# Multi-head graph attention layer with residual and layer normalisation

A Trainium2 kernel in raw Bass, and a series of changes to it. Each change is traced through the code, then its result is given.

The kernel handles eight graphs of 1500 nodes, each in three destination stages of twelve source tiles, and splits the projections into three bf16 parts for the score matmuls. For each pair of heads TensorE writes scores into one of three two-bank `z` buffers, VectorE applies ReLU and mask, TensorE adds the scores again in `lift`, and ScalarE writes the exponentials into one of four `probs` slots. `values` accumulates each group into the single-bank `numer`, which `numer_out` copies to `o_sb` for the transposes, residual, layer normalisation and store. GpSimd builds masks, the splits of every batch but the first, and centred rows, while the sync engine issues loads, mask transposes and stores. Counting semaphores with targets of the form `at(b, per, n)` order the engines, and `misc_full` and `misc_free` pass the shared `misc` bank from round to round.

## The inputs

The reference program's inputs, by name, type and shape:

~~~text
x: float32 [8, 1500, 64]
adj: float32 [8, 1500, 1500]
L0_gnn_kernel: float32 [4, 64, 16]
L0_gnn_attention_kernel: float32 [4, 64, 16]
L0_gnn_attention_kernel_2: float32 [4, 64, 16]
L0_gnn_bias: float32 [1, 1, 4, 16]
~~~

## The kernel

This version passes the check below.

~~~python
from contextlib import ExitStack
import concourse.bass as bass
from concourse import mybir
F32 = mybir.dt.float32
BF16 = mybir.dt.bfloat16
I16 = mybir.dt.int16
I32 = mybir.dt.int32
ALU = mybir.AluOpType
ACT = mybir.ActivationFunctionType
AX_X = mybir.AxisListType.X
P = 128
B, N, F, H, D = 8, 1500, 64, 4, 16
NT = 12
NPAD = NT * P
TAIL = N - (NT - 1) * P
SJ = 4
NS = NT // SJ
W = SJ * P
WIDTH = (W, W, N - 2 * W)
HF = H * D
OW = 32
PAIRS = 2
SV = NT * PAIRS
VB = NS * SV
GB = NS * NT
BUFS = 3
PROBS = 4
BIG = 2.0 ** 100
GAIN = 4.0
LOW = 0.05
EPS = 1e-5
EDGE_BITS, NO_EDGE_BITS = 16512.0, -4992.0
FLOOR = 2.0 ** -40
SELF_PART = (0, 0, 1, 1, 0, 2)
OTHER_PART = (0, 1, 0, 1, 2, 0)
KR = D * len(SELF_PART)
SAFE = 60.0
ROOT_STEPS = 3
ROOT = 3 + 3 * ROOT_STEPS
NEWTON = NS + ROOT - 1
SPLITS = 6 * NS
MAXIMA = NT * H
PARTS = 7
CONSTS = 5
STACK_DMAS = 2 * len(SELF_PART)
TAIL_CUT = 80
EDGE_INCS = (16 * NS, 16 * NS, 16 * NS, 16 * (NS + 1))
TURNS = 16 * SJ
XT_ROUNDS = 2
PROJ_ROUNDS = XT_ROUNDS + NS
VALS_ROUNDS = PROJ_ROUNDS + 2
PREP_ROUNDS = VALS_ROUNDS + 2
ROUNDS = PREP_ROUNDS + NS
VALUES_LAG = 2
PREP_AT = [16, 20, 35, 37, 39, 41, 43, 58, 62]
OUT_AT = 5
NUMER_AT = 3
FINISH_AT = (None, 7, 8, 9, 10, 11, 12, 13, 21)
ROOT_AT = 22
_USES = [n for _, n in sorted([(v, n) for n, v in enumerate(PREP_AT)]
                              + [(SV * k + OUT_AT, -1 - k) for k in range(NS)])]
PREP_PLACE = [1 + _USES.index(k) for k in range(PREP_ROUNDS)]
OUT_PLACE = [1 + _USES.index(-1 - k) for k in range(NS)]
OUT_PLACE_LAST = [1, 2, 3]
def gat_layer(nc, x, adj, w_feat, w_self, w_other, bias, out):
    with ExitStack() as ctx:
        def sb(name, shape, dt):
            return ctx.enter_context(nc.sbuf_tensor(name, shape, dt))
        def sem(name):
            return ctx.enter_context(nc.semaphore(name))
        w_proj = sb("w_proj", [F, 2 * HF], F32)
        w_val = sb("w_val", [F, HF], F32)
        bias_rep = sb("bias_rep", [P, HF], F32)
        ident = sb("ident", [P, P], F32)
        head_sum = sb("head_sum", [P, OW], F32)
        x_sb = [sb(f"x_sb{p}", [P, NT, F], F32) for p in range(2)]
        xT = sb("xT", [F, NPAD], F32)
        proj = sb("proj", [P, NPAD], F32)
        rest = sb("rest", [P, NPAD], F32)
        parts = [sb(f"part{k}", [P, NPAD], BF16) for k in range(3)]
        self_st = [sb(f"self_st{p}", [KR + 3, H, NPAD], BF16) for p in range(2)]
        other_st = [sb(f"other_st{p}", [KR, H, NPAD], BF16) for p in range(2)]
        vals = [sb(f"vals{p}", [P, NT, H, OW], F32) for p in range(2)]
        edges = [sb(f"edges{j}", [P, N], F32) for j in range(SJ)]
        mask = [sb(f"mask{j}", [P, NPAD], BF16) for j in range(SJ)]
        maskT = [sb(f"maskT{k}", [P, NT, W], BF16) for k in range(2)]
        probs = sb("probs", [P, PROBS, H, W], F32)
        o_sb = sb("o_sb", [P, W], F32)
        den = sb("den", [P, SJ * H], F32)
        rden = sb("rden", [P, SJ * H], F32)
        ob = sb("ob", [P, SJ, HF], F32)
        yb = sb("yb", [P, SJ, HF], F32)
        sq = sb("sq", [P, SJ, HF], F32)
        mean = sb("mean", [P, SJ], F32)
        cent = [sb(f"cent{p}", [P, NT, HF], F32) for p in range(2)]
        var = sb("var", [P, NT], F32)
        rstd = sb("rstd", [P, NT], F32)
        nwt = sb("nwt", [P, NT], F32)
        norm = sb("norm", [P, P], F32)
        flag_f = sb("flag_f", [P, 2 * H + 4], F32)
        safe = [sb(f"safe{p}", [1, 1], I32) for p in range(2)]
        row_max = sb("row_max", [P, P], F32)
        row_tmp = sb("row_tmp", [P, P], F32)
        max_part = [sb(f"max_part{k}", [MAXIMA, P], BF16) for k in range(3)]
        shift_w = sb("shift_w", [KR + 3, P], BF16)
        parts_dram = nc.dram_tensor("parts_dram", (3, P, NPAD), BF16).ap()
        z = ctx.enter_context(nc.psum_tensor("z", [P, 2 * BUFS, 512], F32))
        numer = ctx.enter_context(nc.psum_tensor("numer", [P, 512], F32))
        misc = ctx.enter_context(nc.psum_tensor("misc", [P, 512], F32))
        weights_in = sem("weights_in")
        x_in = sem("x_in")
        edges_in = [sem(f"edges_in{j}") for j in range(SJ)]
        consts = sem("consts")
        misc_full = sem("misc_full")
        misc_free = sem("misc_free")
        splits = sem("splits")
        stacks_in = sem("stacks_in")
        mask_made = sem("mask_made")
        mask_in = sem("mask_in")
        scored = sem("scored")
        masked = sem("masked")
        lifted = sem("lifted")
        expd = sem("expd")
        pv_done = sem("pv_done")
        numer_free = sem("numer_free")
        resid = sem("resid")
        squared = sem("squared")
        epi = sem("epi")
        mean_ready = sem("mean_ready")
        centered = sem("centered")
        newton = sem("newton")
        rstd_ready = sem("rstd_ready")
        normed = sem("normed")
        pads = sem("pads")
        x_pads = sem("x_pads")
        mask_pads = sem("mask_pads")
        ident_ready = sem("ident_ready")
        vals_init = sem("vals_init")
        parts_out = sem("parts_out")
        flag = sem("flag")
        safe_ready = sem("safe_ready")
        big_adj_in = sem("big_adj_in")
        big_scored = sem("big_scored")
        big_read = sem("big_read")
        big_max = sem("big_max")
        big_turned = sem("big_turned")
        big_parts = sem("big_parts")
        shift_in = sem("shift_in")
        gate = sem("gate")
        stored = [sem(f"stored{p}") for p in range(2)]
        block = ctx.enter_context(nc.Block())
        def at(b, per, n):
            return b * per + n
        def use(b, n):
            return b * ROUNDS + (PREP_ROUNDS - 1 + n)
        def batches(eng, batch):
            batch(0, 0, first=True)
            with eng.Fori(0, B // 2 - 1) as i:
                batch(2 * i + 1, 1)
                batch(2 * i + 2, 0)
            batch(B - 1, 1, last=True)
        @block.sync
        def _(sp):
            def load_x(b, buf):
                sp.dma_start(x_sb[buf][:, 0:NT - 1, :],
                             x[b, 0:(NT - 1) * P, :].rearrange("(j p) f -> p j f", p=P)).then_inc(x_in, 16)
                sp.dma_start(x_sb[buf][0:TAIL, NT - 1, :], x[b, (NT - 1) * P:N, :]).then_inc(x_in, 16)
            def load_edges(b, st, j):
                r0 = (st * SJ + j) * P
                if r0 + P <= N:
                    sp.dma_start(edges[j][:, :], adj[b, r0:r0 + P, :]).then_inc(edges_in[j], 16)
                else:
                    sp.dma_start(edges[j][0:TAIL_CUT, :], adj[b, r0:r0 + TAIL_CUT, :]).then_inc(edges_in[j], 16)
                    sp.dma_start(edges[j][TAIL_CUT:TAIL, :], adj[b, r0 + TAIL_CUT:N, :]).then_inc(edges_in[j], 16)
            def turn(par, st, j):
                rows = P if (st % NS * SJ + j + 1) * P <= N else 96
                sp.dma_start_transpose(maskT[(par + st) % 2][:, :, j * P:j * P + rows],
                                       mask[j][0:rows, :]).then_inc(mask_in, 16)
            def stack(buf, k, done, written):
                sp.wait_ge(splits, done + (NS, 4 * NS, 6 * NS)[k])
                sp.dma_start(parts_dram[k, :, :], parts[k][:, :]).then_inc(parts_out, 16)
                sp.wait_ge(parts_out, written + 16 * (k + 1))
                for g in range(len(SELF_PART)):
                    rows = slice(g * D, (g + 1) * D)
                    if SELF_PART[g] == k:
                        sp.dma_start(self_st[buf][rows, :, :],
                                     parts_dram[k, 0:HF, :].rearrange("(h d) n -> d h n", h=H)).then_inc(stacks_in, 16)
                    if OTHER_PART[g] == k:
                        sp.dma_start(other_st[buf][rows, :, :],
                                     parts_dram[k, HF:2 * HF, :].rearrange("(h d) n -> d h n", h=H)
                                     ).then_inc(stacks_in, 16)
            sp.sem_inc(stored[0], 32)
            sp.sem_inc(stored[1], 32)
            sp.wait_ge(x_pads, 2)
            load_x(0, 0)
            sp.dma_start(w_proj[:, 0:HF].rearrange("f (h d) -> f h d", h=H),
                         w_self.rearrange("h f d -> f h d")).then_inc(weights_in, 16)
            sp.dma_start(w_proj[:, HF:2 * HF].rearrange("f (h d) -> f h d", h=H),
                         w_other.rearrange("h f d -> f h d")).then_inc(weights_in, 16)
            sp.dma_start(w_val[:, :].rearrange("f (h d) -> f h d", h=H),
                         w_feat.rearrange("h f d -> f h d")).then_inc(weights_in, 16)
            sp.dma_start(bias_rep[:, :],
                         bias.rearrange("a b h d -> (a b) (h d)").broadcast_to([P, HF])).then_inc(weights_in, 16)
            for j in range(SJ):
                load_edges(0, 0, j)
            for k in range(3):
                stack(0, k, 0, 0)
            for j in range(SJ):
                sp.wait_ge(mask_made, j + 1)
                turn(0, 0, j)
                load_edges(0, 1, j)
            def large_scores(b, par):
                with sp.Fori(0, NT - 1) as t:
                    sp.wait_ge(big_read, at(b, MAXIMA, 2) + t * H)
                    sp.dma_start(rest[:, 0:N], adj[b, bass.ts(t, P), :]).then_inc(big_adj_in, 16)
                sp.wait_ge(big_read, at(b, MAXIMA, 2 + (NT - 1) * H))
                sp.dma_start(rest[0:TAIL, 0:N], adj[b, (NT - 1) * P:N, :]).then_inc(big_adj_in, 16)
                sp.wait_ge(big_parts, at(b, PARTS, PARTS))
                for k in range(3):
                    sp.dma_start(self_st[par][KR + k:KR + k + 1, :, :].rearrange("p h (j n) -> p (h j) n", n=P),
                                 max_part[k][:, :]).then_inc(shift_in, 16)
            def store(b, par):
                sp.wait_ge(normed, at(b, 1, 2))
                sp.sem_inc(gate, 1)
                sp.dma_start(out[b, 0:(NT - 1) * P, :].rearrange("(j p) f -> p j f", p=P),
                             cent[par][:, 0:NT - 1, :]).then_inc(stored[par], 16)
                sp.dma_start(out[b, (NT - 1) * P:N, :], cent[par][0:TAIL, NT - 1, :]).then_inc(stored[par], 16)
            def batch(b, par, first=False, last=False):
                sp.wait_ge(safe_ready, at(b, 1, 1))
                sp.sem_inc(gate, 1)
                small = sp.value_load(safe[par][0:1, 0:1], min_val=0, max_val=1)
                with sp.If(small == 0):
                    large_scores(b, par)
                with sp.Else():
                    sp.sem_inc(big_adj_in, 16 * NT)
                    sp.sem_inc(shift_in, 16 * 3)
                for st in range(NS):
                    if not (last and st == NS - 1):
                        for j in range(SJ):
                            if j == 0:
                                sp.wait_ge(masked, at(b, VB, st * SV))
                                sp.sem_inc(gate, 1)
                            sp.wait_ge(mask_made, at(b, NT, (st + 1) * SJ + j + 1))
                            sp.sem_inc(gate, 1)
                            turn(par, st + 1, j)
                            if st + 2 < NS:
                                load_edges(b, st + 2, j)
                            elif not last:
                                load_edges(b + 1, st + 2 - NS, j)
                    if st == 0 and not last:
                        sp.wait_ge(resid, at(b, NS, 1))
                        sp.sem_inc(gate, 1)
                        load_x(b + 1, 1 - par)
                    if st == 1 and not last:
                        for k in range(3):
                            stack(1 - par, k, at(b, SPLITS, SPLITS), at(b, 48, 48))
                if not first:
                    store(b - 1, 1 - par)
                if last:
                    store(b, par)
            batches(sp, batch)
            for p in range(2):
                sp.wait_ge(stored[p], 32 * (B // 2) + 32)
        @block.gpsimd
        def _(pool):
            pool.sem_inc(normed, 1)
            pool.memset(ident[:, :], 0.0).then_inc(consts, 1)
            pool.wait_ge(consts, 1)
            pool.affine_select(out=ident[:, :], in_=ident[:, :], compare_op=ALU.not_equal, fill=1.0, base=0,
                               pattern=[[-1, P]], channel_multiplier=1).then_inc(ident_ready, 1)
            for j in range(SJ):
                pool.memset(mask[j][:, N:NPAD].bitcast(I16), NO_EDGE_BITS).then_inc(mask_pads, 1)
            def make_mask(b, st, j):
                i = st * SJ + j
                rows = P if (i % NT + 1) * P <= N else TAIL
                per = EDGE_INCS[j]
                pool.wait_ge(edges_in[j], at(b, per, per + 16 if st == NS else
                                             per if st == NS - 1 else 16 * (st + 1)))
                if i >= SJ:
                    pool.wait_ge(mask_in, at(b, NS * TURNS, st * TURNS))
                pool.sem_inc(gate, 1)
                pool.tensor_scalar(mask[j][0:rows, 0:N].bitcast(I16), edges[j][0:rows, :],
                                   EDGE_BITS - NO_EDGE_BITS, NO_EDGE_BITS, ALU.mult, ALU.add).then_inc(mask_made, 1)
            pool.wait_ge(mask_pads, SJ)
            for j in range(SJ):
                make_mask(0, 0, j)
            pool.memset(head_sum[:, :], 1.0).then_inc(consts, 1)
            pool.wait_ge(consts, 2)
            pool.affine_select(out=head_sum[:, :], in_=head_sum[:, :], compare_op=ALU.is_ge, fill=0.0, base=0,
                               pattern=[[-D, OW]], channel_multiplier=1).then_inc(consts, 1)
            pool.wait_ge(consts, 3)
            pool.affine_select(out=head_sum[:, :], in_=head_sum[:, :], compare_op=ALU.is_ge, fill=0.0, base=D - 1,
                               pattern=[[D, OW]], channel_multiplier=-1).then_inc(consts, 1)
            pool.memset(shift_w[:, :], 1.0).then_inc(consts, 1)
            def split(k, n):
                cols = slice((k % NS) * W, (k % NS + 1) * W)
                step = k // NS
                if k >= NS:
                    pool.wait_ge(splits, n + k - NS + 1)
                if step in (0, 3, 5):
                    src, dst = ((proj, parts[0]), None, None, (rest, parts[1]), None, (rest, parts[2]))[step]
                    pool.sem_inc(gate, 1)
                    pool.tensor_scalar(dst[:, cols], src[:, cols], 1.0, 0.0, ALU.mult, ALU.add).then_inc(splits, 1)
                elif step == 1:
                    pool.tensor_tensor(rest[:, cols], proj[:, cols], parts[0][:, cols],
                                       ALU.subtract).then_inc(splits, 1)
                elif step == 4:
                    pool.tensor_tensor(rest[:, cols], rest[:, cols], parts[1][:, cols],
                                       ALU.subtract).then_inc(splits, 1)
                else:
                    pool.tensor_tensor(proj[:, cols], proj[:, cols], proj[:, cols], ALU.mult).then_inc(splits, 1)
            def center(b, par, st):
                buf = par if st >= 0 else 1 - par
                rows = cent[buf][:, st % NS * SJ:(st % NS + 1) * SJ, :]
                pool.wait_ge(mean_ready, at(b, NS, st + 1))
                if st == 0:
                    pool.wait_ge(stored[par], (b - par) * 16 + 32)
                pool.tensor_tensor(rows, yb[:, :, :], mean[:, :].unsqueeze(2).broadcast_to([P, SJ, HF]),
                                   ALU.subtract).then_inc(centered, 1)
                pool.wait_ge(centered, at(b, NS, st + 1))
                pool.tensor_tensor(sq[:, :, :], rows, rows, ALU.mult).then_inc(squared, 1)
            def scale_rows(b, par):
                pool.wait_ge(rstd_ready, at(b, 1, 1))
                pool.tensor_tensor(cent[par][:, :, :], cent[par][:, :, :],
                                   rstd[:, :].unsqueeze(2).broadcast_to([P, NT, HF]), ALU.mult).then_inc(normed, 1)
            def batch(b, par, first=False, last=False):
                for st in range(NS):
                    if not (last and st == NS - 1):
                        for j in range(SJ):
                            make_mask(b, st + 1, j)
                    if st == 0:
                        if not first:
                            center(b, par, -1)
                    elif st == 1:
                        if not last:
                            pool.wait_ge(parts_out, at(b, 48, 48))
                            for k in range(SPLITS):
                                if k < NS:
                                    pool.wait_ge(misc_free, use(b, PREP_PLACE[XT_ROUNDS + k]) + 1)
                                if k == 2 * NS:
                                    center(b, par, 0)
                                split(k, at(b, SPLITS, SPLITS))
                        else:
                            center(b, par, 0)
                    else:
                        if not first:
                            scale_rows(b - 1, 1 - par)
                        center(b, par, 1)
            batches(pool, batch)
            center(B, 0, -1)
            scale_rows(B - 1, 1)
        @block.tensor
        def _(pe):
            def xT_round(buf, r, n):
                pe.wait_ge(misc_free, n)
                for k in range(3):
                    j = 6 * r + 2 * k
                    m = nc.tensor.transpose(misc[:, k * P:(k + 1) * P],
                                            x_sb[buf][:, j:j + 2, :].rearrange("p j f -> p (j f)"), ident[:, :])
                m.then_inc(misc_full, 1)
            def proj_round(r, n):
                pe.wait_ge(misc_free, n)
                nc.tensor.matmul(misc[:, 0:W], w_proj[:, :], xT[:, r * W:(r + 1) * W],
                                 start=True, stop=True).then_inc(misc_full, 1)
            def vals_round(r, n):
                pe.wait_ge(misc_free, n)
                for c in range(8 * r, min(8 * r + 8, NT)):
                    m = nc.tensor.matmul(misc[:, (c - 8 * r) * HF:(c - 8 * r + 1) * HF], xT[:, c * P:(c + 1) * P],
                                         w_val[:, :], start=True, stop=True)
                m.then_inc(misc_full, 1)
            def norms_round(r, n, split_done):
                pe.wait_ge(misc_free, n)
                if r == 0:
                    pe.wait_ge(splits, split_done - 3 * NS)
                    for k in range(NS):
                        m = nc.tensor.matmul(misc[k * OW:(k + 1) * OW, 0:W], head_sum[:, :],
                                             proj[:, k * W:(k + 1) * W], start=True, stop=True,
                                             skip_group_check=True)
                else:
                    m = nc.tensor.transpose(misc[:, 0:P], norm[:, :], ident[:, :])
                m.then_inc(misc_full, 1)
            def prep_round(buf, r, n, split_done):
                if r < XT_ROUNDS:
                    xT_round(buf, r, n)
                elif r < PROJ_ROUNDS:
                    proj_round(r - XT_ROUNDS, n)
                elif r < VALS_ROUNDS:
                    vals_round(r - PROJ_ROUNDS, n)
                else:
                    norms_round(r - VALS_ROUNDS, n, split_done)
            def out_round(n):
                pe.wait_ge(misc_free, n)
                for j in range(SJ):
                    m = nc.tensor.transpose(misc[:, j * P:(j + 1) * P], o_sb[:, j * P:(j + 1) * P], ident[:, :])
                m.then_inc(misc_full, 1)
            pe.wait_ge(ident_ready, 1)
            pe.wait_ge(x_in, 32)
            for r in range(PREP_ROUNDS):
                if r == XT_ROUNDS:
                    pe.wait_ge(weights_in, 64)
                if r == VALS_ROUNDS:
                    pe.wait_ge(consts, CONSTS)
                    pe.wait_ge(pads, 3)
                prep_round(0, r, r + 1, SPLITS)
            def scores(v, par, i, start):
                st, c, h = v // SV, v // PAIRS % NT, v % PAIRS * 2 + i
                return nc.tensor.matmul(z[:, v % BUFS * 2 + i, 0:WIDTH[st]], other_st[par][0:KR, h, c * P:(c + 1) * P],
                                        self_st[par][0:KR, h, st * W:st * W + WIDTH[st]], start=start, stop=not start,
                                        skip_group_check=True)
            def score(v, b, par):
                pe.wait_ge(expd, at(b, VB, v + 1))
                scores(v, par, 0, True)
                scores(v, par, 1, True).then_inc(scored, 1)
            def lift(v, b, par, large):
                pe.wait_ge(masked, at(b, VB, v + 1))
                for i in range(2):
                    m = scores(v, par, i, False)
                    if large:
                        st, h = v // SV, v % PAIRS * 2 + i
                        m = nc.tensor.matmul(z[:, v % BUFS * 2 + i, 0:WIDTH[st]], shift_w[KR:KR + 3, :],
                                             self_st[par][KR:KR + 3, h, st * W:st * W + WIDTH[st]],
                                             start=False, stop=True, skip_group_check=True)
                m.then_inc(lifted, 1)
            def values(g, b, par):
                st, c = g // NT, g % NT
                pe.wait_ge(expd, at(b, VB, PAIRS * (g + 1) + BUFS))
                if c == 0:
                    pe.wait_ge(numer_free, at(b, NS, st + 1))
                for h in range(H):
                    m = nc.tensor.matmul(numer[h * OW:(h + 1) * OW, 0:WIDTH[st]], vals[par][:, c, h, :],
                                         probs[:, g % PROBS, h, 0:WIDTH[st]], start=c == 0, stop=c == NT - 1,
                                         skip_group_check=True)
                m.then_inc(pv_done, 1)
            def large_tile(b, par, t, t_read):
                for h in range(H):
                    pe.wait_ge(big_read, at(b, MAXIMA, h + 1) + t_read)
                    for k in range(NS):
                        m = nc.tensor.matmul(z[:, 3 * (h % 2) + k, 0:W],
                                             self_st[par][0:KR, h, bass.ts(t, P)],
                                             other_st[par][0:KR, h, k * W:(k + 1) * W], start=True, stop=True,
                                             skip_group_check=True)
                    m.then_inc(big_scored, 1)
            def large_scores(b, par):
                pe.wait_ge(expd, at(b, VB, BUFS))
                pe.sem_inc(gate, 1)
                with pe.Fori(0, NT) as t:
                    large_tile(b, par, t, t * H)
                pe.wait_ge(big_parts, at(b, PARTS, 3))
                nc.tensor.transpose(z[:, 0, 0:P], row_max[:, :], ident[:, :]).then_inc(big_turned, 1)
                pe.wait_ge(big_parts, at(b, PARTS, PARTS))
            def pairs(b, par, first, last, large):
                for v in range(VB):
                    score(v, b, par)
                    if v == 1 and not first:
                        values(GB - 1, b - 1, 1 - par)
                    if v >= 1:
                        lift(v - 1, b, par, large)
                    g = v // PAIRS - VALUES_LAG
                    if v % PAIRS == 0 and g >= 0:
                        values(g, b, par)
                    if v in PREP_AT and not last:
                        n = PREP_AT.index(v)
                        if n == 0:
                            pe.wait_ge(x_in, at(b, 32, 64))
                        prep_round(1 - par, n, use(b, PREP_PLACE[n]), at(b, SPLITS, 2 * SPLITS))
                    if v % SV == OUT_AT and not (first and v == OUT_AT):
                        k = v // SV
                        pe.wait_ge(numer_free, at(b, NS, k + 1))
                        out_round(use(b, (OUT_PLACE_LAST if last else OUT_PLACE)[k]))
                values(GB - 2, b, par)
                lift(VB - 1, b, par, large)
            def batch(b, par, first=False, last=False):
                pe.wait_ge(stacks_in, at(b, 16 * STACK_DMAS, 16 * STACK_DMAS))
                pe.wait_ge(safe_ready, at(b, 1, 1))
                pe.sem_inc(gate, 1)
                small = pe.value_load(safe[par][0:1, 0:1], min_val=0, max_val=1)
                with pe.If(small == 0):
                    large_scores(b, par)
                    pe.wait_ge(shift_in, at(b, 16 * 3, 16 * 3))
                    pairs(b, par, first, last, large=True)
                with pe.Else():
                    pe.sem_inc(big_scored, MAXIMA)
                    pe.sem_inc(big_turned, 1)
                    pairs(b, par, first, last, large=False)
            batches(pe, batch)
            values(GB - 1, B - 1, 1)
            pe.wait_ge(numer_free, at(B, NS, 1))
            out_round(use(B - 1, NS + 1))
        @block.scalar
        def _(act):
            act.sem_inc(expd, BUFS)
            act.sem_inc(misc_free, 1)
            act.sem_inc(numer_free, 1)
            def take(buf, r, n):
                act.wait_ge(misc_full, n)
                if r < XT_ROUNDS:
                    for k in range(2):
                        m = nc.scalar.copy(
                            xT[:, 6 * P * r:6 * P * (r + 1)].rearrange("f (j k n) -> f j k n", k=2, n=P)[:, :, k, :],
                            misc[k * F:(k + 1) * F, 0:3 * P].rearrange("f (j n) -> f j n", n=P))
                    m.then_inc(misc_free, 1)
                elif r < PROJ_ROUNDS:
                    s0 = (r - XT_ROUNDS) * W
                    nc.scalar.copy(proj[:, s0:s0 + W], misc[:, 0:W]).then_inc(misc_free, 1)
                else:
                    c0 = 8 * (r - PROJ_ROUNDS)
                    c1 = min(c0 + 8, NT)
                    nc.scalar.copy(vals[buf][:, c0:c1, :, 0:D],
                                   misc[:, 0:(c1 - c0) * HF].rearrange("p (c h d) -> p c h d", c=c1 - c0, h=H)
                                   ).then_inc(misc_free, 1)
            def numer_out(b, st):
                act.wait_ge(pv_done, at(b, GB, (st + 1) * NT + PROBS))
                nc.scalar.copy(o_sb[:, :], numer[:, 0:W]).then_inc(numer_free, 1)
            for r in range(VALS_ROUNDS):
                if r == PROJ_ROUNDS:
                    act.wait_ge(vals_init, 4)
                take(0, r, r + 1)
            def batch(b, par, first=False, last=False):
                for v in range(VB):
                    st, g = v // SV, v // PAIRS
                    act.wait_ge(lifted, at(b, VB, v + 1))
                    if v % PAIRS == 0:
                        act.wait_ge(pv_done, at(b, GB, g + 1))
                    nc.scalar.activation(probs[:, g % PROBS, v % PAIRS * 2:v % PAIRS * 2 + 2, 0:WIDTH[st]],
                                         z[:, v % BUFS * 2:v % BUFS * 2 + 2, 0:WIDTH[st]], ACT.Exp, scale=LOW
                                         ).then_inc(expd, 1)
                    if v % SV == NUMER_AT - 2 and not (first and st == 0):
                        numer_out(b, st - 1)
                    if v + 1 in PREP_AT[:VALS_ROUNDS] and not last:
                        n = PREP_AT.index(v + 1)
                        take(1 - par, n, use(b, PREP_PLACE[n]))
            batches(act, batch)
            numer_out(B, -1)
        @block.vector
        def _(dve):
            dve.sem_inc(resid, 1)
            dve.sem_inc(big_read, 2)
            dve.sem_inc(pv_done, PROBS)
            for p in range(2):
                dve.memset(x_sb[p][64:P, NT - 1, :], 0.0).then_inc(x_pads, 1)
            for p in range(2):
                dve.memset(vals[p][:, :, :, :], 0.0).then_inc(vals_init, 1)
                dve.wait_ge(vals_init, 2 * p + 1)
                dve.memset(vals[p][:, :, :, D:D + 1], 1.0).then_inc(vals_init, 1)
            for m in (norm, row_max, row_tmp):
                dve.memset(m[:, :], 0.0).then_inc(pads, 1)
            def split(k):
                cols = slice((k % NS) * W, (k % NS + 1) * W)
                step = k // NS
                if k >= NS:
                    dve.wait_ge(splits, k - NS + 1)
                if step in (0, 3, 5):
                    src, dst = ((proj, parts[0]), None, None, (rest, parts[1]), None, (rest, parts[2]))[step]
                    if step == 0:
                        dve.wait_ge(misc_free, XT_ROUNDS + k + 2)
                    nc.vector.tensor_copy(dst[:, cols], src[:, cols]).then_inc(splits, 1)
                elif step == 1:
                    nc.vector.tensor_tensor(rest[:, cols], proj[:, cols], parts[0][:, cols],
                                            ALU.subtract).then_inc(splits, 1)
                elif step == 4:
                    nc.vector.tensor_tensor(rest[:, cols], rest[:, cols], parts[1][:, cols],
                                            ALU.subtract).then_inc(splits, 1)
                else:
                    nc.vector.tensor_tensor(proj[:, cols], proj[:, cols], proj[:, cols], ALU.mult).then_inc(splits, 1)
            def norms(buf, r, n, flags):
                dve.wait_ge(misc_full, n)
                if r == 0:
                    nc.vector.reduce_max(norm[0:NS * OW, 0:1], misc[0:NS * OW, 0:W], axis=AX_X).then_inc(misc_free, 1)
                else:
                    nc.vector.reduce_max(flag_f[0:1, 0:2 * H],
                                         misc[0:1, 0:NS * OW].rearrange("p (k c) -> p c k", c=OW)[:, 0:2 * H, :],
                                         axis=AX_X).then_inc(misc_free, 1)
                    dve.wait_ge(misc_free, n + 1)
                    nc.vector.reduce_max(flag_f[0:1, 2 * H:2 * H + 2],
                                         flag_f[0:1, 0:2 * H].rearrange("p (k h) -> p k h", h=H),
                                         axis=AX_X).then_inc(flag, 1)
                    dve.wait_ge(flag, flags + 1)
                    nc.vector.tensor_tensor(flag_f[0:1, 2 * H + 2:2 * H + 3], flag_f[0:1, 2 * H:2 * H + 1],
                                            flag_f[0:1, 2 * H + 1:2 * H + 2], ALU.mult).then_inc(flag, 1)
                    dve.wait_ge(flag, flags + 2)
                    nc.vector.tensor_scalar(flag_f[0:1, 2 * H + 3:2 * H + 4], flag_f[0:1, 2 * H + 2:2 * H + 3],
                                            1.0 / 16, SAFE * SAFE, ALU.mult, ALU.is_le).then_inc(flag, 1)
                    dve.wait_ge(flag, flags + 3)
                    nc.vector.tensor_copy(safe[buf][0:1, 0:1], flag_f[0:1, 2 * H + 3:2 * H + 4]).then_inc(safe_ready, 1)
            def large_tile(b, t, rows, steps, adj_in):
                dve.wait_ge(big_adj_in, at(b, 16 * NT, 16) + adj_in)
                nc.vector.tensor_scalar(rest[0:rows, 0:N], rest[0:rows, 0:N], -1.0, BIG,
                                        ALU.add, ALU.mult).then_inc(big_max, 1)
                for h in range(H):
                    dve.wait_ge(big_max, at(b, MAXIMA + NT, h + 1) + steps * (H + 1))
                    dve.wait_ge(big_scored, at(b, MAXIMA, h + 1) + steps * H)
                    for k in range(NS):
                        m = nc.vector.tensor_tensor(proj[0:rows, k * W:k * W + WIDTH[k]],
                                                    z[0:rows, 3 * (h % 2) + k, 0:WIDTH[k]],
                                                    rest[0:rows, k * W:k * W + WIDTH[k]], ALU.add)
                    m.then_inc(big_read, 1)
                    dve.wait_ge(big_read, at(b, MAXIMA, h + 3) + steps * H)
                    nc.vector.reduce_max(row_max[0:rows, bass.ds(h * NT + t, 1)], proj[0:rows, 0:N],
                                         axis=AX_X).then_inc(big_max, 1)
            def large_scores(b):
                with dve.Fori(0, NT - 1) as t:
                    large_tile(b, t, P, t, t * 16)
                large_tile(b, NT - 1, TAIL, NT - 1, 16 * (NT - 1))
                mx, tmp = row_max[:, 0:MAXIMA], row_tmp[:, 0:MAXIMA]
                dve.wait_ge(big_max, at(b, MAXIMA + NT, MAXIMA + NT))
                nc.vector.tensor_scalar(tmp, mx, -BIG / 1024, None, ALU.is_gt).then_inc(big_parts, 1)
                dve.wait_ge(big_parts, at(b, PARTS, 1))
                nc.vector.scalar_tensor_tensor(tmp, mx, -1.0, tmp, ALU.mult, ALU.mult).then_inc(big_parts, 1)
                dve.wait_ge(big_parts, at(b, PARTS, 2))
                nc.vector.scalar_tensor_tensor(mx, tmp, 1.0 + GAIN, tmp, ALU.mult, ALU.min).then_inc(big_parts, 1)
                dve.wait_ge(big_turned, at(b, 1, 1))
                turned, left = z[0:MAXIMA, 0, 0:P], row_tmp[0:MAXIMA, 0:P]
                nc.vector.tensor_copy(max_part[0][:, :], turned).then_inc(big_parts, 1)
                dve.wait_ge(big_parts, at(b, PARTS, 4))
                nc.vector.tensor_tensor(left, turned, max_part[0][:, :], ALU.subtract).then_inc(big_parts, 1)
                dve.wait_ge(big_parts, at(b, PARTS, 5))
                nc.vector.tensor_copy(max_part[1][:, :], left).then_inc(big_parts, 1)
                dve.wait_ge(big_parts, at(b, PARTS, 6))
                nc.vector.tensor_tensor(max_part[2][:, :], left, max_part[1][:, :],
                                        ALU.subtract).then_inc(big_parts, 1)
            def relu_mask(v, b, par):
                st, c = v // SV, v // PAIRS % NT
                banks = z[:, v % BUFS * 2:v % BUFS * 2 + 2, 0:WIDTH[st]]
                if v % SV == 0:
                    dve.wait_ge(mask_in, at(b, NS * TURNS, (st + 1) * TURNS))
                dve.wait_ge(scored, at(b, VB, v + 1))
                nc.vector.scalar_tensor_tensor(
                    banks, banks, FLOOR,
                    maskT[(par + st) % 2][:, c, 0:WIDTH[st]].unsqueeze(1).broadcast_to([P, 2, WIDTH[st]]),
                    ALU.max, ALU.mult).then_inc(masked, 1)
            def finish(step, st, b, par, misc_n):
                buf, t0 = par if st >= 0 else 1 - par, st % NS * SJ
                summed = misc[:, 0:SJ * P].rearrange("p (j c) -> p j c", c=OW)
                if step == 1:
                    dve.wait_ge(misc_full, misc_n)
                    nc.vector.tensor_scalar(den[:, :], summed[:, :, D], 1e-30, None, ALU.max).then_inc(epi, 1)
                elif step == 2:
                    dve.wait_ge(epi, at(b, 4 * NS, 4 * st + 1))
                    nc.vector.reciprocal(rden[:, :], den[:, :]).then_inc(epi, 1)
                elif step == 3:
                    dve.wait_ge(epi, at(b, 4 * NS, 4 * st + 2))
                    nc.vector.tensor_tensor(ob[:, :, :].rearrange("p j (h d) -> p (j h) d", d=D),
                                            summed[:, :, 0:D],
                                            rden[:, :].unsqueeze(2).broadcast_to([P, SJ * H, D]),
                                            ALU.mult).then_inc(misc_free, 1)
                elif step == 4:
                    dve.wait_ge(misc_free, misc_n + 1)
                    nc.vector.tensor_tensor(ob[:, :, :], ob[:, :, :],
                                            bias_rep[:, :].unsqueeze(1).broadcast_to([P, SJ, HF]),
                                            ALU.add).then_inc(epi, 1)
                elif step == 5:
                    dve.wait_ge(epi, at(b, 4 * NS, 4 * st + 3))
                    nc.vector.scalar_tensor_tensor(yb[:, :, :], ob[:, :, :], 0.0,
                                                   x_sb[buf][:, t0:t0 + SJ, :], ALU.max,
                                                   ALU.add).then_inc(resid, 1)
                elif step == 6:
                    dve.wait_ge(resid, at(b, NS, st + 2))
                    nc.vector.reduce_sum(mean[:, :], yb[:, :, :], axis=AX_X).then_inc(epi, 1)
                elif step == 7:
                    dve.wait_ge(epi, at(b, 4 * NS, 4 * st + 4))
                    nc.vector.tensor_scalar(mean[:, :], mean[:, :], 1.0 / HF, None,
                                            ALU.mult).then_inc(mean_ready, 1)
                elif step == 8:
                    dve.wait_ge(squared, at(b, NS, st + 1))
                    nc.vector.reduce_sum(var[:, t0:t0 + SJ], sq[:, :, :], axis=AX_X).then_inc(newton, 1)
            def inverse_root(step, b):
                v, y, t = var[:, :], rstd[:, :], nwt[:, :]
                dve.wait_ge(newton, at(b, NEWTON, NS + step))
                if step == 0:
                    nc.vector.tensor_scalar(v, v, 1.0 / HF, EPS, ALU.mult, ALU.add).then_inc(newton, 1)
                elif step == 1:
                    nc.vector.tensor_scalar(t.bitcast(I32), v.bitcast(I32), 1, None,
                                            ALU.logical_shift_right).then_inc(newton, 1)
                elif step == 2:
                    dve.wait_ge(normed, at(b, 1, 1))
                    nc.vector.tensor_scalar(y.bitcast(I32), t.bitcast(I32), -1.0, float(0x5F3759DF),
                                            ALU.mult, ALU.add).then_inc(newton, 1)
                elif step % 3 == 0:
                    nc.vector.tensor_tensor(t, y, y, ALU.mult).then_inc(newton, 1)
                elif step % 3 == 1:
                    nc.vector.scalar_tensor_tensor(t, t, -0.5, v, ALU.mult, ALU.mult).then_inc(newton, 1)
                else:
                    nc.vector.scalar_tensor_tensor(y, t, 1.5, y, ALU.add, ALU.mult
                                                   ).then_inc(rstd_ready if step == ROOT - 1 else newton, 1)
            for k in range(SPLITS):
                split(k)
            for r in range(2):
                norms(0, r, VALS_ROUNDS + r + 1, 0)
            def batch(b, par, first=False, last=False):
                dve.wait_ge(safe_ready, at(b, 1, 1))
                dve.sem_inc(gate, 1)
                small = dve.value_load(safe[par][0:1, 0:1], min_val=0, max_val=1)
                with dve.If(small == 0):
                    large_scores(b)
                with dve.Else():
                    dve.sem_inc(big_read, MAXIMA)
                    dve.sem_inc(big_max, MAXIMA + NT)
                    dve.sem_inc(big_parts, PARTS)
                for v in range(VB):
                    relu_mask(v, b, par)
                    if v - 1 in PREP_AT[VALS_ROUNDS:] and not last:
                        n = PREP_AT.index(v - 1)
                        norms(1 - par, n - VALS_ROUNDS, use(b, PREP_PLACE[n]), at(b, 3, 3))
                    k = v // SV
                    if v % SV in FINISH_AT and not (first and k == 0):
                        finish(FINISH_AT.index(v % SV), k - 1, b, par,
                               use(b, (OUT_PLACE_LAST if last else OUT_PLACE)[k]))
                    if v - ROOT_AT in range(0, 2 * ROOT, 2) and not first:
                        inverse_root((v - ROOT_AT) // 2, b - 1)
            batches(dve, batch)
            for step in range(1, len(FINISH_AT)):
                finish(step, -1, B, 0, use(B - 1, NS + 1))
            for step in range(ROOT):
                inverse_root(step, B - 1)
_INS = ["x", "adj", "L0_gnn_kernel", "L0_gnn_attention_kernel", "L0_gnn_attention_kernel_2", "L0_gnn_bias"]
def kernel(**inputs):
    import numpy as _np
    import concourse.bacc as _bacc
    from concourse import mybir as _mybir
    from concourse.bass_utils import run_bass_kernel_spmd as _run
    nc = _bacc.Bacc("TRN2", target_bir_lowering=False, num_devices=1)
    arrays, args = {}, []
    for name in _INS:
        a = _np.ascontiguousarray(inputs[name])
        arrays[f"in_{name}"] = a
        args.append(nc.dram_tensor(f"in_{name}", a.shape, _mybir.dt.from_np(a.dtype), kind="ExternalInput").ap())
    out = nc.dram_tensor("out", (B, N, F), F32, kind="ExternalOutput").ap()
    gat_layer(nc, *args, out)
    r = _run(nc, [arrays], core_ids=[0])
    return r.results[0]["out"]
~~~

## The check

Each version is built for the chip and then run in the instruction-level simulator with its race detector on. The run must end, and the outputs must be finite and agree with the reference within bounds. A version can fail by a data race (a PSUM bank conflict among them), a semaphore race, a deadlock, NaN or inf, wrong values, a read of memory that it has not written, or a refusal by the build. The simulator fills memory that was never written with NaN and refuses most reads of bytes that still belong to an earlier tile.

## Change 1, to the kernel above

~~~diff
--- before.py
+++ after.py
@@ -451,13 +451,16 @@
             def pairs(b, par, first, last, large):
                 for v in range(VB):
                     score(v, b, par)
-                    if v == 1 and not first:
-                        values(GB - 1, b - 1, 1 - par)
-                    if v >= 1:
+                    if v % PAIRS == 1:
                         lift(v - 1, b, par, large)
-                    g = v // PAIRS - VALUES_LAG
-                    if v % PAIRS == 0 and g >= 0:
-                        values(g, b, par)
+                    else:
+                        g = v // PAIRS - VALUES_LAG
+                        if g >= 0:
+                            values(g, b, par)
+                        elif not first:
+                            values(GB + g, b - 1, 1 - par)
+                        if v >= 1:
+                            lift(v - 1, b, par, large)
                     if v in PREP_AT and not last:
                         n = PREP_AT.index(v)
                         if n == 0:
@@ -467,7 +470,6 @@
                         k = v // SV
                         pe.wait_ge(numer_free, at(b, NS, k + 1))
                         out_round(use(b, (OUT_PLACE_LAST if last else OUT_PLACE)[k]))
-                values(GB - 2, b, par)
                 lift(VB - 1, b, par, large)
             def batch(b, par, first=False, last=False):
                 pe.wait_ge(stacks_in, at(b, 16 * STACK_DMAS, 16 * STACK_DMAS))
@@ -483,7 +485,8 @@
                     pe.sem_inc(big_turned, 1)
                     pairs(b, par, first, last, large=False)
             batches(pe, batch)
-            values(GB - 1, B - 1, 1)
+            for g in range(GB - VALUES_LAG, GB):
+                values(g, B - 1, 1)
             pe.wait_ge(numer_free, at(B, NS, 1))
             out_round(use(B - 1, NS + 1))
         @block.scalar
~~~

The final two `values` groups of each batch now run in the next batch's `pairs` (or the epilogue), and `lift` and `values` are reordered by the parity of `v`. Two things are to be checked: whether deferred `values` calls read `vals[1 - par]` and `probs` before either is overwritten, and whether the `pv_done`, `expd` and `numer_free` waits form no cycle with the new issue order.

At `v` = 0 and 2, `g` is -2 and -1, so `values(GB + g, b - 1, 1 - par)` issues groups 34 and 35 of the previous batch. `take` rewrites `vals[1 - par]` only after `misc_full` from PE rounds at `v` = 41 and 43. The Trainium skill ("TensorE: Matmul & The Clock Gate") states that matmuls complete in program order, so both groups have read it. Exp at `v` = 4 and 6 reuses `probs` slots 2 and 3. It waits for `pv_done` of 36b + 3 and 36b + 4, which, with the initial 4, mean groups 34 and 35 are done.

Group 35 waits for `expd` of 72b + 3, the initial 3 plus earlier batches' exponentials, whose last `lift` is already issued. ACT reaches `numer_out(b, -1)` after Exp 1, which needs `lift(1)`; PE issues group 35 before that lift. `values(0)` at `v` = 4 then waits for `numer_free` of 3b + 1, which that copy supplies. The epilogue issues the last two groups, making 288 calls against the final wait of 292. Every wait looks back at issued work.

Verdict: it passes the check.

Result: the version passed the check.

## Change 2, to the kernel above

~~~diff
--- before.py
+++ after.py
@@ -56,7 +56,7 @@
 OUT_AT = 5
 NUMER_AT = 3
 FINISH_AT = (None, 7, 8, 9, 10, 11, 12, 13, 21)
-ROOT_AT = 22
+ROOT_AT = 25
 _USES = [n for _, n in sorted([(v, n) for n, v in enumerate(PREP_AT)]
                               + [(SV * k + OUT_AT, -1 - k) for k in range(NS)])]
 PREP_PLACE = [1 + _USES.index(k) for k in range(PREP_ROUNDS)]
@@ -173,7 +173,7 @@
                     sp.dma_start(edges[j][0:TAIL_CUT, :], adj[b, r0:r0 + TAIL_CUT, :]).then_inc(edges_in[j], 16)
                     sp.dma_start(edges[j][TAIL_CUT:TAIL, :], adj[b, r0 + TAIL_CUT:N, :]).then_inc(edges_in[j], 16)
             def turn(par, st, j):
-                rows = P if (st % NS * SJ + j + 1) * P <= N else 96
+                rows = P if (st * SJ + j + 1) * P <= N else 96
                 sp.dma_start_transpose(maskT[(par + st) % 2][:, :, j * P:j * P + rows],
                                        mask[j][0:rows, :]).then_inc(mask_in, 16)
             def stack(buf, k, done, written):
~~~

`ROOT_AT` moves from 22 to 25, and `turn` derives its row count from `st` rather than `st % NS`. Two things are to be checked: whether `turn` still transposes every row of `mask[j]` needed when `st` equals `NS`, and whether `inverse_root` makes its last read of `var` and its `newton` waits before step 8 of `finish` for the following batch touches either.

`turn` is called with `st + 1`, which reaches 3 for the next batch's stage 0. Then `(st * SJ + j + 1) * P` is at least 13·128 = 1664, above 1500, so all four tiles transpose 96 rows although `make_mask` built 128. Columns 96 to 127 of each tile in `maskT` keep stage 1's mask. That gives wrong values, seen only when outputs are compared after the run.

`inverse_root` steps now fall at `v` = 25, 27, ..., 47, and step 10, the last reader of `var`, at `v` = 45. `finish` step 8 for stage 0 also falls at `v` = 45 and stands ahead of it in the loop body, writing `var[:, 0:4]` for batch b. Step 10 waits for `newton` of 14(b - 1) + 13: three sums and steps 0 to 9 already supply it, so the new `reduce_sum`'s increment is not required. The Trainium skill ("VectorE: DVE Perf Modes") says the DRAIN after a DVE instruction does not make a same-engine read-after-write safe. The read of `var` is therefore unordered against that write, which also belongs to the wrong batch. This race occurs in batch 1, during the run.

Verdict: it fails with a data race.

Result: the version failed with a data race.

~~~text
RaceCondition: Single-core race (core 0)
READ(var) without proper synchronization with prior op WRITE(var) which is DVE instruction #199, but this READ is only synchronized with DVE instructions through #196.
Prior Instruction I-10707 : DVE TensorReduce wait:S[squared]>=R[DVE_tmp_10492] out=[dt.float32@var_set:[[12, 128], [1, 4]]] in=[dt.float32@sq_set:[[256, 128], [64, 4], [1, 64]]] op=AluOpType.add axis=AxisListType.X  update:S[newton]++1
[cut]
~~~

## Change 3, on top of change 1

~~~diff
--- before.py
+++ after.py
@@ -51,11 +51,11 @@
 VALS_ROUNDS = PROJ_ROUNDS + 2
 PREP_ROUNDS = VALS_ROUNDS + 2
 ROUNDS = PREP_ROUNDS + NS
-VALUES_LAG = 2
-PREP_AT = [16, 20, 35, 37, 39, 41, 43, 58, 62]
-OUT_AT = 5
-NUMER_AT = 3
-FINISH_AT = (None, 7, 8, 9, 10, 11, 12, 13, 21)
+VALUES_LAG = 3
+PREP_AT = [18, 20, 37, 39, 41, 43, 45, 60, 62]
+OUT_AT = 7
+NUMER_AT = 5
+FINISH_AT = (None, 9, 10, 11, 12, 13, 14, 15, 21)
 ROOT_AT = 22
 _USES = [n for _, n in sorted([(v, n) for n, v in enumerate(PREP_AT)]
                               + [(SV * k + OUT_AT, -1 - k) for k in range(NS)])]
~~~

`VALUES_LAG` rises from 2 to 3, and most positions in `PREP_AT`, `OUT_AT`, `NUMER_AT` and `FINISH_AT` move later. Two things are to be checked: whether `numer_out` and the reuse of `probs` wait only on `values` calls the tensor engine can already reach, and whether every `misc` round, with the `splits` and `squared` counts around it, completes in matching order on all engines.

With `VALUES_LAG` of 3, PE issues group g at `v` = 2g + 6, and the previous batch's groups 33 to 35 at `v` = 0, 2 and 4. `numer_out(b, -1)` now follows Exp 3, which needs `lift(3)`; at `v` = 4 PE issues group 35 before that lift, so the awaited `pv_done` of 36b + 4 is on its way. `values(0)` at `v` = 6 takes the resulting `numer_free`. Exp 2g reuses the slot of group g - 4, issued at `v` = 2g - 2, ahead of `lift(2g)`.

`misc` rounds run at 7, 18, 20, 31, 37 to 45, 55, 60 and 62; `_USES` sorts these same positions, so places match issue order. DVE frees the output rounds at `v` = 11, 35 and 59, before rounds 18, 37 and 60. ACT frees preparation rounds at `v` = 17, 19 and 36 to 44. `finish` step 8 at 45 waits for `squared`, for which GpSimd needs three projections, taken by ACT at 36, 38 and 40, and `mean_ready` from DVE at 39. Round 60's `splits` follow that centring. Each wait is met by earlier work.

Verdict: it passes the check.

Result: the version passed the check.

## Change 4, to the kernel above

~~~diff
--- before.py
+++ after.py
@@ -483,7 +483,8 @@
                     pe.sem_inc(big_turned, 1)
                     pairs(b, par, first, last, large=False)
             batches(pe, batch)
-            values(GB - 1, B - 1, 1)
+            for g in range(GB - VALUES_LAG, GB):
+                values(g, B - 1, 1)
             pe.wait_ge(numer_free, at(B, NS, 1))
             out_round(use(B - 1, NS + 1))
         @block.scalar
~~~

The tensor engine's epilogue now issues `values` for the last `VALUES_LAG` groups of the final batch rather than only for `GB - 1`. Two things are to be checked: whether `numer` receives each group of the final batch exactly once, counting the calls inside `pairs`, and whether the `pv_done` count awaited by `numer_out(B, -1)` is reached only when the last group has been accumulated.

In `pairs` the loop issues groups 0 to 33, `values(GB - 2, b, par)` after it issues group 34, and the next batch issues group 35 at `v` = 1. For the final batch only group 35 remains. The epilogue's `range(GB - VALUES_LAG, GB)` is 34 and 35, so group 34 is added to `numer` twice.

Before the epilogue 8·36 - 1 = 287 calls have raised `pv_done` from 4 to 291. The repeated group 34 makes it 292, exactly what `numer_out(B, -1)` awaits, so ACT may start copying `numer` with group 35 still to come. That group waits only for `expd` of 579, which Exp 71 supplies; the `numer_free` wait applies when `c == 0`, and here `c` is 11. Its head-0 matmul thus writes partitions 0-31 of the single `numer` bank while ACT may be reading all 128 partitions, and no semaphore separates the two. The doubled group is a second fault, but it is seen only when outputs are compared after the run; the unordered accesses occur during it.

Verdict: it fails with a data race.

Result: the version failed with a data race.

~~~text
PsumBankConflict: PSUM bank conflict (core 0): PE WRITE(numer) and the earlier Activation READ(numer) both use PSUM bank 6, partitions 0-31, and nothing orders them: the earlier instruction is Activation instruction #672 and engine PE is only synchronized with Activation instructions through #671. Two engines may not access one 2048-byte PSUM bank within the same 32-partition quadrant at the same time, reads included and whether or not their bytes overlap (here partitions 0-127 on Activation and 0-31 on PE): the bank is one single-ported RAM per partition and the hardware does not arbitrate. On trn2 the NEFF runs to completion and NRT reports TRAINIUM_NC_ERROR_TYPE_PSUM_COLLISION (NRT_EXEC_COMPLETED_WITH_ERR, code 1004), a colliding read can return corrupted data and a colliding Activation or DVE write is mostly dropped; measured for every pairing of a PE write, an Activation read or write and a DVE read or write in one block, clean across quadrants and across banks. Order the two with a semaphore wait, or put them on different banks. (neuron-cc's scheduler fences such pairs, in a pass concourse does not run; Tile serializes the accesses to each PSUM bank.)
[cut]
~~~

## Change 5, on top of change 3

~~~diff
--- before.py
+++ after.py
@@ -470,6 +470,7 @@
                         k = v // SV
                         pe.wait_ge(numer_free, at(b, NS, k + 1))
                         out_round(use(b, (OUT_PLACE_LAST if last else OUT_PLACE)[k]))
+                values(GB - 2, b, par)
                 lift(VB - 1, b, par, large)
             def batch(b, par, first=False, last=False):
                 pe.wait_ge(stacks_in, at(b, 16 * STACK_DMAS, 16 * STACK_DMAS))
~~~

A `values(GB - 2, b, par)` call is added after the loop in `pairs`, ahead of the closing `lift`. Two things are to be checked: whether groups `GB - 3` to `GB - 1` each add to `numer` exactly once across the end of `pairs`, the next batch's start and the epilogue, and whether every `pv_done` count still identifies the group whose `probs` slot or `numer` total its waiter needs.

In the version it starts from, the loop in `pairs` ends with group 32 at `v` = 70, and groups 33, 34 and 35 follow at the next batch's `v` = 0, 2 and 4 or in the epilogue. The added line issues group 34 ahead of them, so groups 33 and 35 are added once and group 34 twice.

`pv_done` now rises by 34 in batch 0 and 37 in each later batch. `probs` stays protected, because Exp 2g also waits for `lift(2g)`, issued after group g - 4. `numer_out(B, -1)` waits for 8·36 + 4 = 292, that is 288 calls: 256 precede batch 7, and its 32nd call is group 28. ACT is held by `lifted` only up to the closing `lift`, and the epilogue's groups come after it. The head-0 matmul of the epilogue's `values(34)` writes partitions 0-31 of the `numer` bank, unordered against ACT's copy of all 128 partitions. The doubled sum is a second fault, visible only when outputs are compared after the run; the conflict is met while it runs.

Verdict: it fails with a data race.

Result: the version failed with a data race.

~~~text
PsumBankConflict: PSUM bank conflict (core 0): Activation READ(numer) and the earlier PE WRITE(numer) both use PSUM bank 6, partitions 0-31, and nothing orders them: the earlier instruction is PE instruction #3773 and engine Activation is only synchronized with PE instructions through #3768. Two engines may not access one 2048-byte PSUM bank within the same 32-partition quadrant at the same time, reads included and whether or not their bytes overlap (here partitions 0-31 on PE and 0-127 on Activation): the bank is one single-ported RAM per partition and the hardware does not arbitrate. On trn2 the NEFF runs to completion and NRT reports TRAINIUM_NC_ERROR_TYPE_PSUM_COLLISION (NRT_EXEC_COMPLETED_WITH_ERR, code 1004), a colliding read can return corrupted data and a colliding Activation or DVE write is mostly dropped; measured for every pairing of a PE write, an Activation read or write and a DVE read or write in one block, clean across quadrants and across banks. Order the two with a semaphore wait, or put them on different banks. (neuron-cc's scheduler fences such pairs, in a pass concourse does not run; Tile serializes the accesses to each PSUM bank.)
[cut]
~~~
